# A change to a kernel

A Trainium2 kernel in raw Bass. Each change is traced through the code before it is run; then its result is given, and at the end why.

## The inputs

From the reference program:

~~~python
kernel_name = 'mk_early_fusion_d1_tok_img768_r4_040168'
~~~

The reference program's inputs, by name, type and shape:

~~~text
x: float32 [32, 3, 128, 128]
txt: float32 [32, 77, 192]
L0_tok_conv_w: float32 [192, 3, 16, 16]
L0_tok_conv_b: float32 [192]
L0_tok_pos_table: float32 [1024, 192]
L0_attn_w_norm1: float32 [192]
L0_attn_W_in: float32 [384, 192]
L0_attn_W_gate: float32 [384, 192]
L0_attn_W_xproj: float32 [128, 384]
L0_attn_W_dt: float32 [384, 96]
L0_attn_b_dt: float32 [384]
L0_attn_A_log: float32 [384, 16]
L0_attn_D_skip: float32 [384]
L0_attn_W_out: float32 [192, 384]
L0_attn_w_ffn_norm: float32 [192]
L0_attn_W_up: float32 [512, 192]
L0_attn_W_gate_ffn: float32 [512, 192]
L0_attn_W_down: float32 [192, 512]
L0_ffn_ln1_g: float32 [192]
L0_ffn_ln1_b: float32 [192]
L0_ffn_in_w: float32 [576, 192]
L0_ffn_in_b: float32 [576]
L0_ffn_out_w: float32 [192, 192]
L0_ffn_out_b: float32 [192]
L0_ffn_mlp_w1: float32 [192, 768]
L0_ffn_mlp_b1: float32 [768]
L0_ffn_mlp_w2: float32 [768, 192]
L0_ffn_mlp_b2: float32 [192]
L0_ffn_ln2_g: float32 [192]
L0_ffn_ln2_b: float32 [192]
L0_ffn_gate_w: float32 [4, 192]
L0_ffn_gate_b: float32 [4]
L0_ffn_exp_w1: float32 [4, 192, 768]
L0_ffn_exp_b1: float32 [4, 768]
L0_ffn_exp_w2: float32 [4, 768, 192]
L0_ffn_exp_b2: float32 [4, 192]
~~~

## The kernel

This version passes the check below. Parts that the changes do not touch are left out, as marked.

~~~python
import concourse.bass as bass
from concourse import mybir
from contextlib import ExitStack
ALU = mybir.AluOpType
ACT = mybir.ActivationFunctionType
AX = mybir.AxisListType
F32 = mybir.dt.float32
F32R = mybir.dt.float32r
B, C_IN, IMG, PATCH = 32, 3, 128, 16
SIDE = IMG // PATCH
NP, NTXT = SIDE * SIDE, 77
L = NP + NTXT
E = 192
E1 = E - 128
KC = C_IN * PATCH * PATCH // 128
GB = 4
G = B // GB
N = GB * L
CH = N // 2
TILES = [(t, min(128, N - t)) for t in range(0, N, 128)]
NT = len(TILES)
DI, S, R = 384, 16, 96
MD = DI // 128
HF = 512
MF = HF // 128
H, HD = 12, E // 12
HP = 64
MH = H * HP // 128
LE = L + 1
HID, NEXP = 768, 4
MM = HID // 128
EW = 2 * HID + MM * E
UPE = MM * 2
NU = NEXP * MM * 2
LH = [(0, 71), (71, 70)]
VW = HD + 1
# ... lines 37 to 43 stand in the diff
                  ("alog", MD * S), ("dsk", MD), ("mb1", MM), ("eb1", NEXP * MM), ("qlo", 1), ("klo", 1)):
    VEC[_name] = (sum(w for _, w in VEC.values()), _w)
VW_ALL = sum(w for _, w in VEC.values())
WEIGHTS = {"win": (2, DI), "wgate": (2, DI), "wxp": (MD, 128), "wdt": (1, DI), "wout": (MD, E),
# ... lines 48 to 78 stand in the diff
            decays = DECAYS[ex] if with_a else 0
            while decays and free(j, d):
                out.append(("dec", d))
                d, decays = d + 1, decays - 1
            for t in range(NT):
                out.append(("eout", ex * NT + t))
                for _ in range(-(-decays // (NT - t))):
                    while not free(j, d):
                        out.append(("scn", j))
# ... lines 88 to 93 stand in the diff
        out = [("dec", 0)]
        for j in range(STEPS + 2):
            out += ([("dec", j + 1)] if j + 1 < STEPS else []) + [("scn", j)]
        return out
    b, want = [], []
    def add(items, steps):
# ... lines 100 to 109 stand in the diff
        return [("S", 4 * q + i) for i in range(4)]
    def scores_t(q):
        return [("nm", q)] + [("S2", 4 * q + i) for i in range(4)]
# ... lines 113 to 140 left out
    for item, n in zip(b, want):
# ... lines 142 to 147 left out
        for _ in range(n):
# ... lines 149 to 158 left out
        self.sem, self.per = sem, per
    def at(self, g, k=None):
        return g * self.per + (self.per if k is None else k)
class Chain:
    def __init__(self, signal, eng):
        self.rises, self.eng, self.k, self.g = signal, eng, 0, 0
    def begin(self, g):
        self.g, self.k = g, 0
    def link(self, ins):
        self.k += 1
        ins.then_inc(self.rises.sem, 1)
        self.eng.wait_ge(self.rises.sem, self.rises.at(self.g, self.k))
    def end(self):
        assert self.k == self.rises.per, self.k
def early_fusion_program(nc, dram, out):
    tokens = nc.dram_tensor("tokens", (B, L, E), F32, kind="Internal").ap()
    with ExitStack() as ctx:
        def sb(name, *shape, dtype=F32):
            return ctx.enter_context(nc.sbuf_tensor(name, list(shape), dtype))
# ... lines 178 to 181 left out
        W = {n: sb("w_" + n, 128, *WEIGHTS[n]) for n in ORDER}
# ... lines 183 to 192 left out
        h0 = sb("h0", 128, NT, E)
        xa = sb("xa", 128, NT, E)
        hn = sb("hn", 128, NT, E)
        acc2 = sb("acc2", 128, NT, E)
        hT = sb("hT", 128, 2, N)
        xmT = sb("xmT", 128, 2, N)
# ... lines 199 to 208 left out
        gs = sb("gs", 128, 5, NT * NEXP)
        gr = sb("gr", 128, 2, NT, NEXP * NEXP)
        gm = sb("gm", 128, 3, NT)
        comb = sb("comb", 128, NT, NEXP)
        cv = sb("cv", 128, 2, E)
# ... lines 214 to 219 stand in the diff
        dt = cut(scan_mem, MD * N, MD, N)
        acc = cut(scan_mem, 2 * MD * N, MD, N)
        abar = cut(scan_mem, 3 * MD * N, NABAR, NPAD)
        cl = cut(scan_mem, 3 * MD * N, MD, N)
        ring = cut(scan_mem, 3 * MD * N + NABAR * NPAD, NRING, NPAD)
        bc = cut(scan_mem, 3 * MD * N + (NABAR + NRING) * NPAD, NBC, 2 * N)
        XPR, CVR = 4, 4
# ... lines 227 to 229 left out
        cvs = cut(scan_mem, o, CVR, E)
        posb = scan_mem[:, o + CVR * E:o + (CVR + 1) * E]
        convb = scan_mem[:, o + (CVR + 1) * E:o + (CVR + 2) * E]
        place0 = cut(ffn_mem, 0, MH, 128)
# ... lines 234 to 240 stand in the diff
        def V(name, i=0, rows=128):
            return vec[0:rows, VEC[name][0] + i:VEC[name][0] + i + 1]
# ... lines 243 to 252 left out
        s_norm, s_tr, e_tr = norms("normalised", NT), norms("transposed", 2), norms("transposed_evac", 4)
# ... lines 254 to 256 left out
        s_dtp, s_dtc, s_dtx = signal("dt_done", 6), signal("dt_clamped", 6), signal("dt_linear", 6)
# ... lines 258 to 263 left out
        s_wo, e_wo, s_x1 = signal("wout_done", NT), signal("wout_evac", NT), signal("x1_again", 1)
        s_h0w = signal("h0_plus_x2", 1)
        s_gu, s_tg, e_gu = signal("gate_up_done", 8), signal("ffn_tanh", 8), signal("gate_up_evac", 8)
        s_wd, e_wd = signal("down_done", NT), signal("down_evac", NT)
# ... lines 268 to 282 left out
        s_e1, e_e1 = signal("expert1_done", NU), signal("expert1_evac", NU)
        s_e2, e_e2 = signal("expert2_done", NEXP * NT), signal("expert2_evac", NEXP * NT)
        s_ew = [signal(f"expert_weights_in_{r}", 16 * NEXP // 2) for r in range(2)]
# ... lines 286 to 292 stand in the diff
        def padded(view):
            return view.rearrange("p (b l) -> p b l", b=GB)[:, :, 1:LP]
        def tok(view):
            return view.rearrange("p (b l) -> p b l", b=GB)
        def chunk(c):
            return slice(CH * c, CH * c + CH)
        def expert(ex):
            return cut(ew[:, ex % 2, :], 0, 2, HID), cut(ew[:, ex % 2, :], 2 * HID, MM, E)
# ... lines 301 to 305 left out
        def _(sp):
# ... lines 307 to 310 left out
            for dst, n in ((cw, "cw"), (posb, "pos"), (convb, "cb")):
                sp.dma_start(dst, dram[n]).then_inc(s_cc.sem, 16)
# ... lines 313 to 342 left out
            def rows(g, states, first):
                for s in states:
                    if s == 0:
                        sp.wait_ge(e_xpj.sem, e_xpj.at(g))
                    if s >= NROW:
                        sp.wait_ge(s_bc.sem, s_bc.at(g, s - NROW + 1))
                    elif not first:
                        sp.wait_ge(s_bc.sem, s_bc.at(g - 1))
                    row = brows[32 * (s % NROW):32 * (s % NROW) + 1, :]
                    sp.dma_start(row[:, 0:N], xd[R + s:R + s + 1, :]).then_inc(s_row[s % NROW].sem, 16)
                    sp.dma_start(row[:, N:2 * N], xd[R + S + s:R + S + s + 1, :]).then_inc(s_row[s % NROW].sem, 16)
            def store(g):
                for t, (t0, nr) in enumerate(TILES):
                    sp.wait_ge(e_e2.sem, e_e2.at(g, (NEXP - 1) * NT + t + 1))
                    sp.dma_start(out[g, t0:t0 + nr, :], acc2[0:nr, t, :]).then_inc(s_out.sem, 16)
            def expert_weights(ex, used_by=None, outputs=0):
                if used_by is not None:
                    sp.wait_ge(s_e2.sem, s_e2.at(used_by, outputs))
                sp.dma_start(ew[:, ex % 2, :], dram["ew"][ex, :, :]).then_inc(s_ew[ex % 2].sem, 16)
            def group(g, first, e=None):
                load(g, first)
                rows(g, range(NROW), first)
                if e is None:
# ... lines 366 to 379 stand in the diff
            group(1, False)
            with sp.Fori(2, G) as g:
                group(g, False, g - 2)
            for ex in (2, 3):
                expert_weights(ex, G - 2, (ex - 1) * NT)
# ... lines 385 to 390 left out
            sp.wait_ge(s_out.sem, s_out.at(G - 1))
        @block.tensor
        def _(pe):
            mm = nc.tensor.matmul
            def transposes(g, k, bank):
                for t, (t0, rows) in enumerate(TILES):
                    if k != 3:
                        pe.wait_ge(s_norm[k].sem, s_norm[k].at(g, t + 1))
                    src = xa if k in (3, 4) else hn
                    hold(pe, "pe")
                    bank0 = P[:, bank, t0:t0 + rows] if t < 4 else P[:, bank + 2, 0:rows]
                    bank1 = P[0:E1, bank + 1, t0:t0 + rows] if t < 4 else P[0:E1, bank + 2, 64:64 + rows]
                    nc.tensor.transpose(bank0, src[0:rows, t, 0:128], ident[0:rows, 0:rows])
# ... lines 404 to 424 stand in the diff
                            pe.wait_ge(e_tr[0].sem, e_tr[0].at(a))
                        if k >= 2:
                            pe.wait_ge(e_z.sem, e_z.at(a, k - 1))
                        k2(P[:, 4 + 2 * (k % 2), 0:CH], W["win"], m, c)
                        k2(P[:, 5 + 2 * (k % 2), 0:CH], W["wgate"], m, c).then_inc(s_zg.sem, 1)
                    elif kind == "xp":
                        if k == 0:
                            pe.wait_ge(e_z.sem, e_z.at(a))
                        for kt in range(MD):
                            last = mm(P[:, 4 + k, 0:CH], W["wxp"][:, kt, :], zu[:, kt, chunk(k)],
                                      start=(kt == 0), stop=(kt == MD - 1))
                        last.then_inc(s_xpj.sem, 1)
                    elif kind == "dt":
# ... lines 438 to 440 left out
                        if k >= 4:
                            pe.wait_ge(s_dtc.sem, s_dtc.at(a, k - 3))
                            pe.wait_ge(s_dtx.sem, s_dtx.at(a, k - 3))
                        mm(P[:, 4 + k % 4, 0:CH], W["wdt"][0:R, 0, 128 * m:128 * m + 128], xd[0:R, chunk(c)],
                           start=True, stop=True).then_inc(s_dtp.sem, 1)
# ... lines 446 to 461 stand in the diff
                        if t == 0:
                            pe.wait_ge(e_e1.sem, e_e1.at(e, UPE * ex + UPE))
                        if k >= 2:
                            pe.wait_ge(e_e2.sem, e_e2.at(e, k - 1))
                        for kt in range(MM):
                            last = mm(P[0:rows, 2 + k % 2, 0:E], ge[:, kt, t0:t0 + rows],
                                      expert(ex)[1][:, kt, :], start=(kt == 0), stop=(kt == MM - 1))
                        last.then_inc(s_e2.sem, 1)
# ... lines 470 to 479 left out
                        pe.wait_ge(e_S2.sem, e_S2.at(g, 4 * pb + pr - 3))
                return 2 * (x % 2)
# ... lines 482 to 508 stand in the diff
                            pe.wait_ge(e_tr[2].sem, e_tr[2].at(b))
                        if k == 2 * MH:
# ... lines 511 to 514 left out
                        k2(P[:, 4 + k % 4, 0:CH], W[w], m, c, k1=E1 + 1).then_inc(s_qk.sem, 1)
# ... lines 516 to 526 left out
                    elif kind == "S":
# ... lines 528 to 533 left out
                        for a, m, c in unit_heads(hg):
                            r = slice(HP * a, HP * a + HP)
                            last = mm(P[0:n, bank + a, LE * c:LE * c + LE], qr[r, m, sample % 2, q0:q0 + n],
                                      kr[r, m, sample % 2, :], start=True, stop=True)
                        last.then_inc(s_S.sem, 1)
                    elif kind == "nm":
# ... lines 540 to 542 left out
                        for q, (q0, n) in enumerate(LH):
                            hold(pe, "pe")
                            last = nc.tensor.transpose(P[0:2 * H, 4, q0:q0 + n],
# ... lines 546 to 553 left out
                        for m in range(MH):
                            last = mm(P[:, 6 + m // 3, LE * (m % 3):LE * (m % 3) + LE], place[:, m, :], mT[:, :],
# ... lines 556 to 611 left out
                    elif kind == "gate":
                        pe.wait_ge(e_tr[4].sem, e_tr[4].at(b))
                        for t, (t0, rows) in enumerate(TILES):
                            dst = P[0:rows, 4, NEXP * t:NEXP * t + NEXP]
                            mm(dst, xmT[:, 0, t0:t0 + rows], W["gw"][:, 0, :], start=True, stop=False)
                            last = mm(dst, xmT[0:E1 + 1, 1, t0:t0 + rows], W["gw"][0:E1 + 1, 1, :],
# ... lines 618 to 620 left out
                        for t, (t0, rows) in enumerate(TILES):
                            dst = P[0:NEXP, 5, t0:t0 + rows] if t < 4 else P[0:NEXP, 6, 0:rows]
                            last = nc.tensor.transpose(dst, comb[0:rows, t, :], ident[0:rows, 0:rows])
                            if t in (3, 4):
                                last.then_inc(s_cbT.sem, 1)
                    elif kind == "b2":
                        t0, rows = TILES[k]
# ... lines 628 to 638 left out
            for p in range(NPAIR):
# ... lines 640 to 642 left out
                for kt in range(KC):
                    last = mm(P[:, p % 4, 0:E], xp[:, p % XPR, kt, :], cw[:, kt, :],
                              start=(kt == 0), stop=(kt == KC - 1))
                last.then_inc(s_conv.sem, 1)
# ... lines 647 to 657 stand in the diff
            pe.wait_ge(e_b2.sem, e_b2.at(0))
# ... lines 659 to 675 stand in the diff
            def A(out_, in_, func, **k):
                return nc.scalar.activation(out_, in_, func, **k)
            def evac_transposed(g, k, bank, dst, scale=None, bias=None):
                parts = [(0, P[:, bank, 0:512], dst[:, 0, 0:512], 0, 128),
                         (0, P[0:E1, bank + 1, 0:512], dst[0:E1, 1, 0:512], 1, E1),
                         (1, P[:, bank + 2, 0:N - 512], dst[:, 0, 512:N], 0, 128),
                         (1, P[0:E1, bank + 2, 64:64 + N - 512], dst[0:E1, 1, 512:N], 1, E1)]
                for late, src, d, slab, rows in parts:
                    act.wait_ge(s_tr[k].sem, s_tr[k].at(g, 1 + late))
                    kw = {}
                    if scale:
                        kw["scale"] = V(scale, slab, rows)
                    if bias:
                        kw["bias"] = V(bias, slab, rows)
                    A(d, src, ACT.Identity, **kw).then_inc(e_tr[k].sem, 1)
            def decay(g, k):
                state, m = divmod(k, MD)
                if k == 0:
                    act.wait_ge(s_rst.sem, s_rst.at(g))
                if k >= NABAR:
# ... lines 696 to 706 stand in the diff
                        A(zu[:, m, chunk(c)], P[:, 5 + 2 * (k % 2), 0:CH], ACT.Tanh, scale=0.5
                          ).then_inc(s_tanh.sem, 1)
                    elif kind == "xp":
                        act.wait_ge(s_xpj.sem, s_xpj.at(a, k + 1))
                        A(xd[:, chunk(k)], P[:, 4 + k, 0:CH], ACT.Copy).then_inc(e_xpj.sem, 1)
                    elif kind == "dt":
                        m, c = divmod(k, 2)
                        act.wait_ge(s_dtp.sem, s_dtp.at(a, k + 1))
                        act.wait_ge(s_dtc.sem, s_dtc.at(a, k + 1))
                        A(dt[:, m, chunk(c)], P[:, 4 + k % 4, 0:CH], ACT.Identity, bias=V("bdt", m)
                          ).then_inc(s_dtx.sem, 1)
                    elif kind == "dtend":
                        chain.link(A(cl[:, :, :], cl[:, :, :], ACT.Exp))
                        A(cl[:, :, :], cl[:, :, :], ACT.Ln, bias=1.0).then_inc(s_sp.sem, 1)
                        chain.end()
                    elif kind == "dec":
                        decay(a, k)
                    elif kind == "act":
                        ex, r = divmod(k, UPE)
                        m, c = divmod(r, 2)
# ... lines 727 to 745 stand in the diff
                        if k == 2 * MH:
                            act.wait_ge(s_S2.sem, s_S2.at(b, 8))
                        A(dst[:, m, :, 0:L], P[:, 4 + k % 4, 0:CH].rearrange("p (s l) -> p s l", s=2), ACT.Identity
# ... lines 749 to 759 left out
                    elif kind == "nm":
                        act.wait_ge(s_mt.sem, s_mt.at(b, k + 1))
                        A(mT[:, 0:L], P[0:2 * H, 4, 0:L], ACT.Copy).then_inc(e_mt.sem, 1)
                    elif kind == "S2":
# ... lines 764 to 770 left out
                        dst = pT[0:n, kh * H + 6 * hg:kh * H + 6 * hg + 6, :].rearrange("p (a c) l -> p a c l", a=2)
                        src = P[0:n, bank:bank + 2, 0:3 * LE].rearrange("p a (c l) -> p a c l", l=LE)
                        A(dst, src[:, :, :, 0:L], ACT.Exp).then_inc(e_S2.sem, 1)
                    elif kind == "cT":
                        act.wait_ge(s_cT.sem, s_cT.at(b, k + 1))
                        A(hT[:, 0, k * L:k * L + L], P[:, 4, 0:L], ACT.Copy).then_inc(e_cT.sem, 1)
                        A(hT[0:E1, 1, k * L:k * L + L], P[0:E1, 4, 256:256 + L], ACT.Copy).then_inc(e_cT.sem, 1)
# ... lines 778 to 782 left out
                    elif kind == "gate":
                        act.wait_ge(s_mx.sem, s_mx.at(b))
                        A(gs[:, 2, :], gs[:, 1, :], ACT.Exp).then_inc(s_ex.sem, 1)
            act.wait_ge(s_w.sem, 16 * (len(ORDER) + 6))
# ... lines 787 to 802 stand in the diff
            chain_a, chain_b = Chain(c_dve_a, dve), Chain(c_dve_b, dve)
            def moments(src, g, k, chain):
                mv = mvs[k > 0]
                for t, (t0, rows) in enumerate(TILES):
                    ins = T.bn_stats(stats[0:rows, t, :], src[0:rows, t, :])
                chain.link(ins)
                hold(dve, "dve")
                for t, (t0, rows) in enumerate(TILES):
                    ins = T.bn_aggr(mv[0:rows, t, :], stats[0:rows, t, :])
                ins.then_inc(s_mv[k].sem, 1)
                dve.wait_ge(s_sc[k].sem, s_sc[k].at(g))
            def scaled(dst, src, k, col, t, centre=True):
                rows = TILES[t][1]
                s = sms[k > 0][0:rows, col, t:t + 1]
                if centre:
# ... lines 818 to 827 stand in the diff
                if j == 0:
                    dve.wait_ge(s_rst.sem, s_rst.at(g))
# ... lines 830 to 832 left out
                if j >= NRING:
                    dve.wait_ge(s_add.sem, s_add.at(g, j - NRING + 1))
                T.tensor_tensor(padded(ring[:, j % NRING, :]), tok(zu[:, m, :]), tok(bc[:, s % NBC, 0:N]),
                                ALU.mult).then_inc(s_bx.sem, 1)
            def scan(g, j):
# ... lines 838 to 840 left out
                T.tensor_tensor_scan(v, abar[:, j % NABAR, :], v, 0.0, ALU.mult, ALU.add).then_inc(s_h.sem, 1)
            def hc(g, j):
# ... lines 843 to 845 left out
                T.tensor_tensor(v, v, tok(bc[:, s % NBC, N:2 * N]), ALU.mult).then_inc(s_hc.sem, 1)
            def scan_step(g, k):
                if k < STEPS:
                    bx(g, k)
                if 1 <= k <= STEPS:
# ... lines 851 to 864 stand in the diff
                        v = zu[:, m, chunk(c)]
                        T.scalar_tensor_tensor(out=v, in0=v, scalar=1.0, in1=P[:, 4 + 2 * (k % 2), 0:CH],
                                               op0=ALU.add, op1=ALU.mult).then_inc(e_z.sem, 1)
                    elif kind == "dt":
                        m, c = divmod(k, 2)
                        dve.wait_ge(s_dtp.sem, s_dtp.at(a, k + 1))
                        T.tensor_scalar(cl[:, m, chunk(c)], P[:, 4 + k % 4, 0:CH], V("bdt", m), SPC,
                                        ALU.add, ALU.min).then_inc(s_dtc.sem, 1)
                    elif kind == "dtend":
                        dve.wait_ge(s_sp.sem, s_sp.at(a))
                        dve.wait_ge(s_dtx.sem, s_dtx.at(a))
# ... lines 876 to 883 left out
                        T.tensor_tensor(zu[:, :, :], zu[:, :, :], dt[:, :, :], ALU.mult).then_inc(s_u.sem, 1)
# ... lines 885 to 887 left out
                    elif kind == "eout":
                        ex, t = divmod(k, NT)
# ... lines 890 to 898 left out
            def gates(g):
                link = chain_b.link
# ... lines 901 to 912 left out
                for x in range(NEXP):
# ... lines 914 to 916 left out
                    ins = T.tensor_tensor(gr[:, 1, :, cols], l3, lx, ALU.is_equal)
# ... lines 918 to 932 left out
                T.tensor_copy(combT[:, 0:512], P[0:NEXP, 5, 0:512]).then_inc(e_cbT.sem, 1)
                dve.wait_ge(s_cbT.sem, s_cbT.at(g, 2))
# ... lines 935 to 973 stand in the diff
                        v = dst[:, m, :, 0:L]
                        T.scalar_tensor_tensor(out=v, in0=v.bitcast(F32), scalar=V(low),
                                               in1=P[:, 4 + k % 4, 0:CH].rearrange("p (s l) -> p s l", s=2),
                                               op0=ALU.mult, op1=ALU.add).then_inc(e_qk.sem, 1)
# ... lines 978 to 980 left out
                    elif kind == "S":
# ... lines 982 to 986 left out
                        dst = mf[0:n, q, :].rearrange("p (m a) -> p a m", a=2)[:, :, 3 * hg:3 * hg + 3]
                        src = P[0:n, bank:bank + 2, 0:3 * LE].rearrange("p a (c l) -> p a c l", l=LE)[:, :, :, 0:L]
                        T.tensor_reduce(dst, src, AX.X, ALU.max, negate=True).then_inc(e_S.sem, 1)
# ... lines 990 to 1026 left out
            def project(g, after_b):
                if after_b is not None:
                    dve.wait_ge(s_x5b.sem, s_x5b.at(after_b))
                for t in range(NT):
                    ins = scaled(xa, h0n, 0, 2, t)
# ... lines 1032 to 1036 left out
                for t, (t0, rows) in enumerate(TILES):
                    ins = T.tensor_tensor(h0[0:rows, t, :], h0n[0:rows, t, :], xa[0:rows, t, :], ALU.add)
                ins.then_inc(s_h0w.sem, 1)
# ... lines 1040 to 1048 left out
            for ins in (T.tensor_scalar(W["win"][:], W["win"][:], 0.5, None, ALU.mult),
                        T.tensor_scalar(W["wup"][:], W["wup"][:], 0.5, None, ALU.mult),
# ... lines 1051 to 1056 left out
                ins.then_inc(s_setup.sem, 1)
            for mv in mvs:
                T.memset(mv[:], 1.0)
            dve.wait_ge(s_negA.sem, 1)
# ... lines 1061 to 1079 stand in the diff
            chain_a, chain_b = Chain(c_pool_a, pool), Chain(c_pool_b, pool)
            def scales(g, k, link):
                mv, sm = mvs[k > 0], sms[k > 0]
                def power(dst, src):
                    return Q.tensor_tensor(sm[:, dst, :], sm[:, src, :], half[:], ALU.pow)
                pool.wait_ge(s_mv[k].sem, s_mv[k].at(g))
                mean, var = mv[:, :, 0], mv[:, :, 1]
                if k == 1:
                    link(Q.tensor_tensor(sm[:, 0, :], mean, mean, ALU.mult))
                    link(Q.tensor_tensor(sm[:, 0, :], sm[:, 0, :], var, ALU.add))
                    hold(pool, "pool")
                    link(Q.tensor_scalar(sm[:, 1, :], sm[:, 0, :], 1e-6, None, ALU.add))
                    power(2, 1).then_inc(s_sc[k].sem, 1)
                    return
                hold(pool, "pool")
                link(Q.tensor_scalar(sm[:, 1, :], var, 1e-5, None, ALU.add))
                if k == 3:
                    power(2, 1).then_inc(s_sc[k].sem, 1)
                    return
                link(power(2, 1))
                link(Q.tensor_tensor(sm[:, 3, :], var, sm[:, 2, :], ALU.mult))
                link(Q.tensor_tensor(sm[:, 4, :], sm[:, 3, :], sm[:, 2, :], ALU.mult))
                hold(pool, "pool")
                link(Q.tensor_scalar(sm[:, 3, :], sm[:, 4, :], 1e-6 if k == 0 else 1e-5, None, ALU.add))
                link(power(5, 3))
                Q.tensor_tensor(sm[:, 6, :], sm[:, 2, :], sm[:, 5, :], ALU.mult).then_inc(s_sc[k].sem, 1)
            def broadcast(g, s):
                slot = s_row[s % NROW]
                pool.wait_ge(slot.sem, slot.at(g, 32 * (s // NROW + 1)))
                if s >= NBC:
                    pool.wait_ge(s_hc.sem, s_hc.at(g, MD * (s - NBC + 1)))
                    pool.wait_ge(s_add.sem, s_add.at(g, MD * (s - NBC + 1)))
# ... lines 1112 to 1115 left out
                Q.partition_broadcast(bc[:, s % NBC, :], brows[r:r + 1, :]).then_inc(s_bc.sem, 1)
                pool.wait_ge(s_bc.sem, s_bc.at(g, s + 1))
            def scan_step(g, kind, k):
# ... lines 1119 to 1122 left out
                elif kind == "scn" and k >= 2:
# ... lines 1124 to 1127 left out
                        pool.wait_ge(s_add.sem, s_add.at(g, j - MD + 1))
                    y = tok(acc[:, m, :])
# ... lines 1130 to 1144 stand in the diff
                    elif kind == "norm":
                        scales(b, k, chain_b.link)
# ... lines 1147 to 1152 left out
                    elif kind == "tr" and k == 3:
                        for t, (t0, rows) in enumerate(TILES):
                            pool.wait_ge(e_ow.sem, e_ow.at(b, t + 1))
                            Q.tensor_tensor(hn[0:rows, t, :], xa[0:rows, t, :], mb2[0:rows, :], ALU.add
# ... lines 1157 to 1169 stand in the diff
    def tiles(a, m=None):
        k = -(-a.shape[0] // 128)
# ... lines 1172 to 1184 left out
    A, F = "L0_attn_", "L0_ffn_"
# ... lines 1186 to 1210 left out
         "wup": tiles(w[A + "W_up"].T), "wdn": tiles(w[A + "W_down"].T),
# ... lines 1212 to 1236 left out
~~~

## The check

Each version is built for the chip and then run in the instruction-level simulator with its race detector on. The run must end, and the outputs must be finite and agree with the reference within bounds. A version can fail by a data race, a semaphore race, a deadlock, NaN or inf, wrong values, a read of memory that it has not written, or a refusal by the build. The simulator fills memory that was never written with NaN and refuses most reads of bytes that still belong to an earlier tile.

## Change 1, to the kernel above

~~~diff
--- before.py
+++ after.py
@@ -37,7 +37,7 @@
 LP = L + 1
 NPAD = GB * LP
 STEPS = S * MD
-NABAR, NRING, NBC, NROW = 6, 5, 2, 4
+NABAR, NRING, NBC, NROW = 5, 5, 2, 4
 SPC = 30.0
 VEC = {}
 for _name, _w in (("w1n", 2), ("wfn", 2), ("g1", 2), ("b1", 2), ("g2", 2), ("b2", 2), ("bdt", MD),
@@ -48,31 +48,28 @@
            "wgf": (2, HF), "wup": (2, HF), "wdn": (MF, E), "wq": (2, H * HP), "wk": (2, H * HP),
            "wv": (2, E), "wo": (2, E), "mw1": (2, HID), "mw2": (MM, E), "gw": (2, NEXP)}
 ORDER = list(WEIGHTS)
-AT = [0, 1, 2, 4, 5, 6, 8, 9, 10, 10, 10, 10, 10, 11, 11, 11, 11]
-DECAYS = [0, 10, 10, 6]
-def expert_bank(k):
-    return k % 2 if k < UPE else (0, 1, 4, 5, 6, 7)[(k - UPE) % 6]
+AT = [0, 3, 5, 6, 7, 9, 10, 11, 13, 14, 15, 16, 17, 18, 19, 20, 21]
+AT_HEAD = [22, 25] + [27 + u for u in range(8)] + [36, 37, 37, 38, 38] + [40, 44]
+DECAYS = [0, 0, 0, 0]
 def free(j, d):
     return d < STEPS and (d < NABAR or d - j < NABAR - 1)
-def first_phase(with_a, with_e):
+def first_phase(with_a, with_b, with_e):
     a = [("norm", 0), ("tr", 0)] + [("z", u) for u in range(2 * MD)] + [("xp", c) for c in range(2)]
     a += [("dt", u) for u in range(2 * MD)] + [("dtend", 0)]
+    b = [("norm", 1), ("tr", 1)] + [("gu", u) for u in range(2 * MF)] + [("dn", t) for t in range(NT)]
+    b += [("norm", 2), ("tr", 2)]
+    beside = (list(zip(AT, a)) if with_a else []) + (list(zip(AT_HEAD, b)) if with_b else [])
     if not with_e:
-        return a, 0, 0
-    out, j, d, k = [("mm", 0), ("mm", 1)], 0, 0, 0
+        return [item for _, item in beside], 0, 0
+    out, j, d = [("mm", 0), ("mm", 1)], 0, 0
     for u in range(NU):
         ex, r = divmod(u, UPE)
         out.append(("act", u))
-        if u + 2 < UPE + 2:
+        if u + 2 < NU:
             out.append(("mm", u + 2))
-        elif u + 6 < NU:
-            out.append(("mm", u + 6))
-        while with_a and k < len(a) and AT[k] == u:
-            out.append(a[k])
-            k += 1
-        if u == UPE - 1:
-            out += [("mm", v) for v in range(UPE + 2, UPE + 6)]
-        if with_a and ex >= 2 and r % 2 == 1 and j < d:
+        while beside and beside[0][0] == u:
+            out.append(beside.pop(0)[1])
+        if r % 2 == 1 and j < d:
             out.append(("scn", j))
             j += 1
         if r == UPE - 1:
@@ -88,6 +85,7 @@
                         j += 1
                     out.append(("dec", d))
                     d, decays = d + 1, decays - 1
+    assert not beside
     return out, j, d
 def second_phase(with_b, with_s, j=0, d=0):
     if not with_b:
@@ -100,10 +98,6 @@
         for n, it in enumerate(items):
             b.append(it)
             want.append(steps * (n + 1) // len(items) - steps * n // len(items))
-    add([("norm", 1), ("tr", 1)], 0)
-    add([("gu", u) for u in range(2 * MF)], 8)
-    add([("dn", t) for t in range(NT)], 1)
-    add([("norm", 2), ("tr", 2)], 0)
     add([("qk", u) for u in range(2 * MH)], 5)
     add([("v", u) for u in range(4)], 1)
     def scores(q):
@@ -214,6 +208,7 @@
         brows = sb("brows", 128, 2 * N)
         scan_mem = sb("scan_mem", 128, 3 * MD * N + NABAR * NPAD + NRING * NPAD + NBC * 2 * N)
         ffn_mem = sb("ffn_mem", 128, MM * N + 4 * H * VW)
+        ge_mem = sb("ge_mem", 128, MM * N)
         def cut(mem, at, n, width):
             return mem[:, at:at + n * width].rearrange("p (a b) -> p a b", a=n)
         zu = cut(scan_mem, 0, MD, N)
@@ -234,7 +229,7 @@
         gf = cut(ffn_mem, 0, MF, N)
         pT = cut(ffn_mem, 0, 2 * H, L)
         g1 = cut(ffn_mem, 0, MM, N)
-        ge = cut(ffn_mem, 0, MM, N)
+        ge = cut(ge_mem, 0, MM, N)
         vaug = cut(ffn_mem, MM * N, 4, H * VW)
         combT = ffn_mem[0:NEXP, MM * N:MM * N + N]
         P = ctx.enter_context(nc.psum_tensor("P", [128, 8, 512], F32))
@@ -286,7 +281,7 @@
         c_dve_a, c_dve_b, c_act = signal("dve_chain_a", 3), signal("dve_chain_b", 33), signal("act_chain", 1)
         c_pool_a, c_pool_b = signal("pool_chain_a", 6), signal("pool_chain_b", 10)
         SETUP = 14
-        BEGUN = first_phase(True, True)[1:]
+        BEGUN = first_phase(True, True, True)[1:]
         NPAIR = B // 2
         def hold(eng, name):
             eng.sem_inc(s_past[name].sem, 1)
@@ -366,14 +361,11 @@
                     rows(g, range(NROW, S), first)
                     return
                 expert_weights(2, e, NT)
-                rows(g, range(NROW, NROW + 1), first)
                 expert_weights(3, e, 2 * NT)
-                rows(g, range(NROW + 1, NROW + 3), first)
                 expert_weights(0, e, 3 * NT)
-                rows(g, range(NROW + 3, NROW + 5), first)
                 store(e)
                 expert_weights(1, e, 4 * NT)
-                rows(g, range(NROW + 5, S), first)
+                rows(g, range(NROW, S), first)
             expert_weights(0)
             expert_weights(1)
             group(0, True)
@@ -404,21 +396,42 @@
                     last = nc.tensor.transpose(bank1, src[0:rows, t, 128:E], ident[0:rows, 0:rows])
                     if t in (3, 4):
                         last.then_inc(s_tr[k].sem, 1)
-            def tile_out(g, t, lhs, rhs, done, freed, slabs):
+            def tile_out(g, t, lhs, rhs, done, freed, slabs, bank0=0):
                 t0, rows = TILES[t]
                 if t >= 4:
                     pe.wait_ge(freed.sem, freed.at(g, t - 3))
                 for j, (kt, kr_) in enumerate(slabs):
-                    last = mm(P[0:rows, t % 4, 0:E], lhs[0:kr_, kt, t0:t0 + rows], rhs[0:kr_, kt, :],
+                    last = mm(P[0:rows, bank0 + t % 4, 0:E], lhs[0:kr_, kt, t0:t0 + rows], rhs[0:kr_, kt, :],
                               start=(j == 0), stop=(j == len(slabs) - 1))
                 last.then_inc(done.sem, 1)
             def k2(bank, w, m, c, src=hT, k1=E1):
                 mm(bank, w[:, 0, 128 * m:128 * m + 128], src[:, 0, chunk(c)], start=True, stop=False)
                 return mm(bank, w[0:k1, 1, 128 * m:128 * m + 128], src[0:k1, 1, chunk(c)], start=False, stop=True)
-            def phase_one(a, e):
-                for kind, k in first_phase(a is not None, e is not None)[0]:
-                    if kind == "tr":
+            def phase_one(a, b, e):
+                for kind, k in first_phase(a is not None, b is not None, e is not None)[0]:
+                    if kind == "tr" and k == 0:
                         transposes(a, 0, 4)
+                    elif kind == "tr":
+                        if k == 1:
+                            pe.wait_ge(e_wo.sem, e_wo.at(b))
+                            if a is not None:
+                                pe.wait_ge(s_dtc.sem, s_dtc.at(a))
+                                pe.wait_ge(s_dtx.sem, s_dtx.at(a))
+                        else:
+                            pe.wait_ge(e_wd.sem, e_wd.at(b))
+                        transposes(b, k, 4)
+                    elif kind == "gu":
+                        m, c = divmod(k, 2)
+                        if k == 0:
+                            pe.wait_ge(e_tr[1].sem, e_tr[1].at(b))
+                        if k >= 2:
+                            pe.wait_ge(e_gu.sem, e_gu.at(b, k - 1))
+                        k2(P[:, 4 + 2 * (k % 2), 0:CH], W["wgf"], m, c)
+                        k2(P[:, 5 + 2 * (k % 2), 0:CH], W["wup"], m, c).then_inc(s_gu.sem, 1)
+                    elif kind == "dn":
+                        if k == 0:
+                            pe.wait_ge(e_gu.sem, e_gu.at(b))
+                        tile_out(b, k, gf, W["wdn"], s_wd, e_wd, [(j, 128) for j in range(MF)], 4)
                     elif kind == "z":
                         m, c = divmod(k, 2)
                         if k == 0:
@@ -446,16 +459,11 @@
                     elif kind == "mm":
                         ex, r = divmod(k, UPE)
                         m, c = divmod(r, 2)
-                        if k >= UPE + 6:
-                            pe.wait_ge(e_e1.sem, e_e1.at(e, k - 5))
-                        elif k < UPE + 2 and k >= 2:
+                        if k >= 2:
                             pe.wait_ge(e_e1.sem, e_e1.at(e, k - 1))
-                        elif k == UPE + 2 and a is not None:
-                            pe.wait_ge(s_dtc.sem, s_dtc.at(a))
-                            pe.wait_ge(s_dtx.sem, s_dtx.at(a))
                         if r == 0:
                             pe.wait_ge(s_ew[ex % 2].sem, s_ew[ex % 2].at(e, 16 * (ex // 2 + 1)))
-                        k2(P[:, expert_bank(k), 0:CH], expert(ex)[0], m, c, xmT).then_inc(s_e1.sem, 1)
+                        k2(P[:, k % 2, 0:CH], expert(ex)[0], m, c, xmT).then_inc(s_e1.sem, 1)
                     elif kind == "eout":
                         ex, t = divmod(k, NT)
                         t0, rows = TILES[t]
@@ -482,27 +490,11 @@
             def phase_two(b, s, begun=(0, 0)):
                 for kind, k in second_phase(b is not None, s is not None, *begun):
                     if kind == "tr":
-                        if k == 1:
-                            pe.wait_ge(e_wo.sem, e_wo.at(b))
-                        elif k == 2:
-                            pe.wait_ge(e_wd.sem, e_wd.at(b))
-                        elif k == 3:
+                        if k == 3:
                             pe.wait_ge(e_ow.sem, e_ow.at(b))
                         elif k == 4:
                             pe.wait_ge(e_m2.sem, e_m2.at(b))
                         transposes(b, k, 0)
-                    elif kind == "gu":
-                        m, c = divmod(k, 2)
-                        if k == 0:
-                            pe.wait_ge(e_tr[1].sem, e_tr[1].at(b))
-                        if k >= 2:
-                            pe.wait_ge(e_gu.sem, e_gu.at(b, k - 1))
-                        k2(P[:, 4 + 2 * (k % 2), 0:CH], W["wgf"], m, c)
-                        k2(P[:, 5 + 2 * (k % 2), 0:CH], W["wup"], m, c).then_inc(s_gu.sem, 1)
-                    elif kind == "dn":
-                        if k == 0:
-                            pe.wait_ge(e_gu.sem, e_gu.at(b))
-                        tile_out(b, k, gf, W["wdn"], s_wd, e_wd, [(j, 128) for j in range(MF)])
                     elif kind == "qk":
                         c, _, m, _, w = q_or_k(k)
                         if k == 0:
@@ -647,11 +639,11 @@
             pe.wait_ge(s_w.sem, 16 * (len(ORDER) + 6))
             pe.wait_ge(s_setup.sem, SETUP)
             pe.wait_ge(e_conv.sem, NPAIR)
-            phase_one(0, None)
+            phase_one(0, None, None)
             phase_two(None, 0)
             project(0)
             pe.wait_ge(e_wo.sem, e_wo.at(0))
-            phase_one(1, None)
+            phase_one(1, 0, None)
             pe.wait_ge(s_dtc.sem, s_dtc.at(1))
             pe.wait_ge(s_dtx.sem, s_dtx.at(1))
             phase_two(0, 1)
@@ -659,17 +651,17 @@
             project(1)
             with pe.Fori(2, G) as g:
                 pe.wait_ge(e_wo.sem, e_wo.at(g - 1))
-                phase_one(g, g - 2)
+                phase_one(g, g - 1, g - 2)
                 pe.wait_ge(e_e2.sem, e_e2.at(g - 2))
                 phase_two(g - 1, g, BEGUN)
                 pe.wait_ge(e_b2.sem, e_b2.at(g - 1))
                 project(g)
             pe.wait_ge(e_wo.sem, e_wo.at(G - 1))
-            phase_one(None, G - 2)
+            phase_one(None, G - 1, G - 2)
             pe.wait_ge(e_e2.sem, e_e2.at(G - 2))
             phase_two(G - 1, None)
             pe.wait_ge(e_b2.sem, e_b2.at(G - 1))
-            phase_one(None, G - 1)
+            phase_one(None, None, G - 1)
         @block.scalar
         def _(act):
             chain = Chain(c_act, act)
@@ -696,11 +688,18 @@
                     act.wait_ge(s_h.sem, s_h.at(g, k - NABAR + 1))
                 A(padded(abar[:, k % NABAR, :]), tok(dt[:, m, :]), ACT.Exp,
                   scale=negA[:, m * S + state:m * S + state + 1]).then_inc(s_ab.sem, 1)
-            def phase_one(a, e):
-                for kind, k in first_phase(a is not None, e is not None)[0]:
-                    if kind == "tr":
+            def phase_one(a, b, e):
+                for kind, k in first_phase(a is not None, b is not None, e is not None)[0]:
+                    if kind == "tr" and k == 0:
                         chain.begin(a)
                         evac_transposed(a, 0, 4, hT, "w1n")
+                    elif kind == "tr":
+                        evac_transposed(b, k, 4, hT, *(("wfn",), ("g1", "b1"))[k - 1])
+                    elif kind == "gu":
+                        m, c = divmod(k, 2)
+                        act.wait_ge(s_gu.sem, s_gu.at(b, k + 1))
+                        A(gf[:, m, chunk(c)], P[:, 4 + 2 * (k % 2), 0:CH], ACT.Tanh, scale=0.5
+                          ).then_inc(s_tg.sem, 1)
                     elif kind == "z":
                         m, c = divmod(k, 2)
                         act.wait_ge(s_zg.sem, s_zg.at(a, k + 1))
@@ -727,19 +726,14 @@
                         act.wait_ge(s_e1.sem, s_e1.at(e, k + 1))
                         if ex and r == 0:
                             act.wait_ge(s_e2.sem, s_e2.at(e, ex * NT))
-                        A(ge[:, m, chunk(c)], P[:, expert_bank(k), 0:CH], ACT.Gelu, bias=V("eb1", ex * MM + m)
+                        A(ge[:, m, chunk(c)], P[:, k % 2, 0:CH], ACT.Gelu, bias=V("eb1", ex * MM + m)
                           ).then_inc(e_e1.sem, 1)
             def phase_two(b, s, begun=(0, 0)):
                 for kind, k in second_phase(b is not None, s is not None, *begun):
                     if kind == "dec":
                         decay(s, k)
                     elif kind == "tr":
-                        evac_transposed(b, k, 0, xmT if k == 4 else hT, *((), ("wfn",), ("g1", "b1"), (), ("g2", "b2"))[k])
-                    elif kind == "gu":
-                        m, c = divmod(k, 2)
-                        act.wait_ge(s_gu.sem, s_gu.at(b, k + 1))
-                        A(gf[:, m, chunk(c)], P[:, 4 + 2 * (k % 2), 0:CH], ACT.Tanh, scale=0.5
-                          ).then_inc(s_tg.sem, 1)
+                        evac_transposed(b, k, 0, *((hT,), (xmT, "g2", "b2"))[k - 3])
                     elif kind == "qk":
                         c, dst, m, _, _ = q_or_k(k)
                         act.wait_ge(s_qk.sem, s_qk.at(b, k + 1))
@@ -787,16 +781,16 @@
             A(negA[:], vec[:, VEC["alog"][0]:VEC["alog"][0] + MD * S], ACT.Exp).then_inc(s_negA.sem, 1)
             act.wait_ge(s_negA.sem, 2)
             act.wait_ge(s_setup.sem, SETUP)
-            phase_one(0, None)
+            phase_one(0, None, None)
             phase_two(None, 0)
-            phase_one(1, None)
+            phase_one(1, 0, None)
             phase_two(0, 1)
             with act.Fori(2, G) as g:
-                phase_one(g, g - 2)
+                phase_one(g, g - 1, g - 2)
                 phase_two(g - 1, g, BEGUN)
-            phase_one(None, G - 2)
+            phase_one(None, G - 1, G - 2)
             phase_two(G - 1, None)
-            phase_one(None, G - 1)
+            phase_one(None, None, G - 1)
         @block.vector
         def _(dve):
             T = nc.vector
@@ -818,10 +812,10 @@
                     return T.tensor_scalar(dst[0:rows, t, :], src[0:rows, t, :], mvs[k > 0][0:rows, t, 0:1], s,
                                            ALU.subtract, ALU.mult)
                 return T.tensor_scalar(dst[0:rows, t, :], src[0:rows, t, :], s, None, ALU.mult)
-            def plus_psum(g, t, dst, done, evac):
+            def plus_psum(g, t, dst, done, evac, bank0=0):
                 rows = TILES[t][1]
                 dve.wait_ge(done.sem, done.at(g, t + 1))
-                T.tensor_tensor(dst[0:rows, t, :], dst[0:rows, t, :], P[0:rows, t % 4, 0:E], ALU.add
+                T.tensor_tensor(dst[0:rows, t, :], dst[0:rows, t, :], P[0:rows, bank0 + t % 4, 0:E], ALU.add
                                 ).then_inc(evac.sem, 1)
             def bx(g, j):
                 s, m = divmod(j, MD)
@@ -851,14 +845,40 @@
                     scan(g, k - 1)
                 if k >= 2:
                     hc(g, k - 2)
-            def phase_one(a, e):
-                for kind, k in first_phase(a is not None, e is not None)[0]:
-                    if kind == "norm":
+            def phase_one(a, b, e):
+                link = chain_b.link
+                if b is not None:
+                    chain_b.begin(b)
+                for kind, k in first_phase(a is not None, b is not None, e is not None)[0]:
+                    if kind == "norm" and k == 0:
                         chain_a.begin(a)
                         dve.wait_ge(s_h0.sem, s_h0.at(a))
                         moments(h0n, a, 0, chain_a)
                         for t in range(NT):
                             scaled(hn, h0n, 0, 6, t).then_inc(s_norm[0].sem, 1)
+                    elif kind == "norm" and k == 1:
+                        moments(xa, b, 1, chain_b)
+                        for t in range(NT):
+                            scaled(hn, xa, 1, 2, t, centre=False).then_inc(s_norm[1].sem, 1)
+                    elif kind == "norm" and k == 2:
+                        dve.wait_ge(e_wd.sem, e_wd.at(b))
+                        moments(h0, b, 2, chain_b)
+                        for t in range(NT):
+                            scaled(hn, h0, 2, 6, t).then_inc(s_norm[2].sem, 1)
+                        for t in range(NT):
+                            ins = scaled(xa, h0, 2, 2, t)
+                        link(ins)
+                    elif kind == "gu":
+                        m, c = divmod(k, 2)
+                        dve.wait_ge(s_tg.sem, s_tg.at(b, k + 1))
+                        v = gf[:, m, chunk(c)]
+                        link(T.scalar_tensor_tensor(out=v, in0=v, scalar=1.0, in1=P[:, 4 + 2 * (k % 2), 0:CH],
+                                                    op0=ALU.add, op1=ALU.mult))
+                        T.tensor_tensor(v, v, P[:, 5 + 2 * (k % 2), 0:CH], ALU.mult).then_inc(e_gu.sem, 1)
+                    elif kind == "dn":
+                        if k == 0:
+                            dve.wait_ge(s_h0w.sem, s_h0w.at(b))
+                        plus_psum(b, k, h0, s_wd, e_wd, 4)
                     elif kind == "z":
                         m, c = divmod(k, 2)
                         dve.wait_ge(s_tanh.sem, s_tanh.at(a, k + 1))
@@ -935,39 +955,14 @@
                 T.tensor_copy(combT[:, 512:N], P[0:NEXP, 6, 0:N - 512]).then_inc(e_cbT.sem, 1)
             def phase_two(b, s, begun=(0, 0)):
                 link = chain_b.link
-                if b is not None:
-                    chain_b.begin(b)
                 for kind, k in second_phase(b is not None, s is not None, *begun):
                     if kind == "scn":
                         scan_step(s, k)
-                    elif kind == "norm" and k == 1:
-                        moments(xa, b, 1, chain_b)
-                        for t in range(NT):
-                            scaled(hn, xa, 1, 2, t, centre=False).then_inc(s_norm[1].sem, 1)
-                    elif kind == "norm" and k == 2:
-                        dve.wait_ge(e_wd.sem, e_wd.at(b))
-                        moments(h0, b, 2, chain_b)
-                        for t in range(NT):
-                            scaled(hn, h0, 2, 6, t).then_inc(s_norm[2].sem, 1)
-                        for t in range(NT):
-                            ins = scaled(xa, h0, 2, 2, t)
-                        link(ins)
                     elif kind == "norm" and k == 3:
                         dve.wait_ge(e_m2.sem, e_m2.at(b))
                         moments(hn, b, 3, chain_b)
                         for t in range(NT):
                             scaled(xa, hn, 3, 2, t).then_inc(s_norm[4].sem, 1)
-                    elif kind == "gu":
-                        m, c = divmod(k, 2)
-                        dve.wait_ge(s_tg.sem, s_tg.at(b, k + 1))
-                        v = gf[:, m, chunk(c)]
-                        link(T.scalar_tensor_tensor(out=v, in0=v, scalar=1.0, in1=P[:, 4 + 2 * (k % 2), 0:CH],
-                                                    op0=ALU.add, op1=ALU.mult))
-                        T.tensor_tensor(v, v, P[:, 5 + 2 * (k % 2), 0:CH], ALU.mult).then_inc(e_gu.sem, 1)
-                    elif kind == "dn":
-                        if k == 0:
-                            dve.wait_ge(s_h0w.sem, s_h0w.at(b))
-                        plus_psum(b, k, h0, s_wd, e_wd)
                     elif kind == "qk":
                         c, dst, m, low, _ = q_or_k(k)
                         dve.wait_ge(s_hi.sem, s_hi.at(b, k + 1))
@@ -1061,19 +1056,19 @@
             T.tensor_scalar(negA[:], negA[:], -1.0, None, ALU.mult).then_inc(s_negA.sem, 1)
             dve.wait_ge(s_setup.sem, SETUP)
             dve.wait_ge(s_negA.sem, 2)
-            phase_one(0, None)
+            phase_one(0, None, None)
             phase_two(None, 0)
             project(0, None)
-            phase_one(1, None)
+            phase_one(1, 0, None)
             phase_two(0, 1)
             project(1, 0)
             with dve.Fori(2, G) as g:
-                phase_one(g, g - 2)
+                phase_one(g, g - 1, g - 2)
                 phase_two(g - 1, g, BEGUN)
                 project(g, g - 1)
-            phase_one(None, G - 2)
+            phase_one(None, G - 1, G - 2)
             phase_two(G - 1, None)
-            phase_one(None, G - 1)
+            phase_one(None, None, G - 1)
         @block.gpsimd
         def _(pool):
             Q = nc.gpsimd
@@ -1130,15 +1125,17 @@
                     Q.tensor_tensor(y, y, padded(ring[:, j % NRING, :]), ALU.add).then_inc(s_add.sem, 1)
                     if m == MD - 1 and state + NBC < S:
                         broadcast(g, state + NBC)
-            def phase_one(a, with_e):
-                chain_a.begin(a)
-                scales(a, 0, chain_a.link)
-                for kind, k in first_phase(True, with_e)[0]:
-                    if kind in ("dec", "scn"):
+            def phase_one(a, b, e):
+                if a is not None:
+                    chain_a.begin(a)
+                if b is not None:
+                    chain_b.begin(b)
+                for kind, k in first_phase(a is not None, b is not None, e is not None)[0]:
+                    if kind == "norm":
+                        scales(b if k else a, k, (chain_b if k else chain_a).link)
+                    elif kind in ("dec", "scn"):
                         scan_step(a, kind, k)
             def phase_two(b, s, first_b, begun=(0, 0)):
-                if b is not None:
-                    chain_b.begin(b)
                 for kind, k in second_phase(b is not None, s is not None, *begun):
                     if kind in ("dec", "scn"):
                         scan_step(s, kind, k)
@@ -1157,13 +1154,14 @@
                                             ).then_inc(s_x5b.sem, 1)
             pool.wait_ge(s_setup.sem, SETUP)
             pool.wait_ge(s_negA.sem, 2)
-            phase_one(0, False)
+            phase_one(0, None, None)
             phase_two(None, 0, True)
-            phase_one(1, False)
+            phase_one(1, 0, None)
             phase_two(0, 1, True)
             with pool.Fori(2, G) as g:
-                phase_one(g, True)
+                phase_one(g, g - 1, g - 2)
                 phase_two(g - 1, g, False, BEGUN)
+            phase_one(None, G - 1, G - 2)
             phase_two(G - 1, None, False)
 def layouts(np, i):
     f = lambda a: np.ascontiguousarray(np.asarray(a, np.float32))
~~~

### Trace

**Step 1, hunks in order.**
- `NABAR` goes 6 → 5. This touches `abar`'s slot count, `ring` and `bc` offsets, the `scan_mem` size and `free`.
- `AT`, `AT_HEAD`, `DECAYS` and `first_phase`: the FFN of group b joins phase one. `expert_bank` is removed.
- `second_phase` loses norm 1/2, tr 1/2, gu and dn.
- `ge_mem` is new and `ge` moves into it.
- `BEGUN` takes three arguments.
- SP: rows from `NROW` on move behind the weight loads and `store(e)`.
- PE: `tile_out` gains `bank0`. tr 1/2, gu and dn move into phase one on banks 4 to 7. `mm` uses banks `k % 2`.
- ACT, DVE and Pool receive the same moves. `chain_b.begin` moves to phase one. Pool gains `phase_one(None, G - 1, G - 2)`.

**Step 2, the schedule list.** N = 4·141 = 564, so NT = 5; UPE = 12, NU = 48. List `a` has 2+6+2+6+1 = 17 items and `AT` has 17. List `b` has 2+8+5+2 = 17, and `AT_HEAD` has 2+8+5+2 = 17. Entries never decrease, and `AT` ends at 21 before 22, so `while beside and beside[0][0] == u` pops every item by u = 44. `assert not beside` holds. With `DECAYS` all zero, `d` stays 0, so no dec or scn is emitted and `BEGUN` = (0, 0), the default already used by `phase_two(0, 1)`.

**Step 3, does the second phase still cover 48 steps?** The removed `add` lines carried weights of 8 and 1. The consuming loop and any draining tail are left out. The old default call started at (0, 0) and the old loop call started ahead, so the left-out code handled two different remainders. This stays open on unseen lines.

**Step 4, `NABAR` = 5.** `cl` needs 3·564 = 1692 words and `abar` has 5·568 = 2840, so `cl` stays below `ring`. `decay` waits `s_h.at(g, k - NABAR + 1)`. Scan index d−5 is issued in scn d−4, which needs j > d−4, that is d−j < 4, exactly `d - j < NABAR - 1`. Slot reuse and order agree.

**Step 5, expert matmul banks.** At u = 0 the list is mm 0, mm 1, act 0, mm 2. mm 2 writes bank 0 after `e_e1.at(e, 1)`, which act 0 raises. Middle trip: mm 13 after act 11 waits for 12, raised by act 11. Last: mm 47 comes after act 45 and waits for 46. eout stays on banks 2 and 3, with `e_e2.at(e, k - 1)` from k = 2. The removed `s_dtc`/`s_dtx` wait guarded mm on banks 4 to 7, which mm no longer touches.

**Step 6, banks 4 to 7 shared by a and b.** Does tr 1 overwrite dt results? It waits `s_dtc.at(a)` and `s_dtx.at(a)`, both readers of dt. gu 0 writes 4, 5 after `e_tr[1].at(b)`; gu 1 writes 6, 7, whose reads have ended too; gu k ≥ 2 waits `e_gu.at(b, k - 1)`. ACT's read precedes `s_tg`, and DVE's second read raises `e_gu`. dn 0 waits all eight `e_gu`; dn 4 returns to bank 4 after `freed.at(g, 1)`. `plus_psum(b, k, h0, s_wd, e_wd, 4)` reads the same bank. tr 2 waits all `e_wd`, and qk 0 waits `e_tr[2].at(b)`. Bank 7 was last read under `e_wd`. No engine pair meets on a bank here.

**Step 7, `hT` and `hn`.** `hT` of a is read by z, then rewritten by ACT's tr 1 evacuation. That waits `s_tr[1]`, raised by a transpose behind the z matmuls; the Trainium skill (TensorE page) states matmuls complete in program order. The same holds for gu reads before tr 2. `hn`: norm 1 writes it after tr 0 of a read it; DVE has passed `s_tanh`, which follows `s_zg` and so tr 0. norm 2 writes it behind `e_wd`, after tr 1.

**Step 8, `gf`, `ge` and `xa`.** `gf` still lies at `ffn_mem` 0 while e's experts run; they read the separate `ge`, so there is no clash. `g1` and `pT` of the preceding group were read by PE before gu; ACT's write waits `s_gu`. `combT` starts at MM·N = 3384, past `gf`'s 2256 words. `ge` act 0 of the next group waits `s_e1`, raised behind the old eouts on PE; later experts wait `s_e2.at(e, ex * NT)`. Act writes all of `ge` before eout, which waits `UPE * ex + UPE`. `xa` of b is made by `project(b)`; the next norm 1 comes on the same queue after norm 0's chain waits, or after expert 0's eouts in the tail. norm 2 overwrites it after norm 1's own reads.

**Step 9, chains and small tiles.** Pool's chain b has 3 + 6 + 1 = 10 links, matching 10. DVE's links move in order and begin once per b. Where b is `None` no chain b begins and phase two has no b items. `sms[1]` is rewritten only after `s_mv[k]`, which DVE raises after its earlier reads on a strict FIFO queue. The tail `phase_one(None, G - 1, G - 2)` gives Pool norms 1 and 2; the final call without a or b has none.

**Step 10, deadlock through SP.** `rows(g, range(NROW))` needs `e_xpj`, raised by the xp items at u = 13 and 14, which need only experts 0 and 1. Expert 2 is first read by mm 24 at u = 22, and its load waits for 5 outputs, issued after u = 11. Expert 3, mm 36 at u = 34, waits for 10, issued after u = 23. Expert 0 waits for 15, `store(e)` for 20 evacuations, expert 1 for 20. None needs a scan. Row 4 needs a broadcast, and scans begin only in phase two, after which nothing earlier depends on it. Every other wait points backwards in the shared list.

**Step 11, evacuation arguments.** `((hT,), (xmT, "g2", "b2"))[k - 3]` gives `hT` for 3 and `xmT` for 4; `[k - 1]` gives `wfn`, then `g1`, `b1`. These match the old tuple. Operands on each engine are of the old kinds.

**Step 12, space.** The growth is 3384·4 − 568·4 = 11264 bytes per partition. Visible large tiles in words: weights 12232, four token tiles 3840, `hT` and `xmT` 2256, `scan_mem` 13012, `ffn_mem` 4200, `ge_mem` 3384, `brows` 1128, `ew` 5376. That makes 45428 words, 181712 bytes, against about 208 KiB usable (212992). Attention tiles, `xd`, `h0n` and small ones are declared in left-out lines and could take most of the rest. The total cannot be formed; the smaller `NABAR` gives some back.

**Step 13, forecast.** No race or cycle appears in the printed lines. The riskiest new access is tr 1 on banks 4 to 6 behind dt, closed by `pe.wait_ge(s_dtx.sem, s_dtx.at(a))` with its `s_dtc` partner. What remains is a tight SBUF and the unseen tail of `second_phase`. A pass is the likelier result, with a build refusal for space next.

Verdict before the run: it passes the check (chance of passing: 77 in 100).

### Result

The version passed the check.

## Why change 1 passed

A near version deadlocked:

~~~text
DeadlockException: Deadlock detected!
simulate(): machine quiescent with 15 timeline(s) still parked — deadlock:
  Core 0: PE waits for SP, SP waits for PL, PL waits for DVE, DVE waits for ACT, ACT waits for PE.
  The program has branches, so an instruction said to be still to come may never run.
  Core 0: PE is stuck at I-2067 (Matmult, kernel.py:411): expert_weights_in_1 (Sem216) is 16 and must be >= 32. SP I-316 (DMACopy, kernel.py:356) would add 16, but comes 3 instructions after I-311, where SP is stuck; 4 more instructions would add to it.
[cut]
~~~

From that version to this one:

~~~diff
--- before.py
+++ after.py
@@ -362,12 +362,9 @@
                     return
                 expert_weights(2, e, NT)
-                rows(g, range(NROW, NROW + 1), first)
                 expert_weights(3, e, 2 * NT)
-                rows(g, range(NROW + 1, NROW + 3), first)
                 expert_weights(0, e, 3 * NT)
-                rows(g, range(NROW + 3, NROW + 5), first)
                 store(e)
                 expert_weights(1, e, 4 * NT)
-                rows(g, range(NROW + 5, S), first)
+                rows(g, range(NROW, S), first)
             expert_weights(0)
             expert_weights(1)
~~~

With `DECAYS = [0, 0, 0, 0]`, the list of phase one holds no `dec` or `scn`, so the scan begins only in phase two, after all 48 expert units. SP must therefore not wait for this group's scan progress before the loads of experts 2 and 3.

Row 4 waits `s_bc.at(g, 1)`, the first broadcast of that group. The near version placed `rows(g, range(NROW, NROW + 1), first)` between the loads of experts 2 and 3. Its PE stopped at `expert_weights_in_1` 16 of 32, which is expert 3's wait, `16 * (ex // 2 + 1)`. SP was stuck three instructions before that load, waiting for Pool; the only wait on a Pool semaphore between the loads of experts 2 and 3 is row 4's `s_bc`. Pool waited for DVE, DVE for ACT, ACT for PE. The printed lines show the pair: Pool waits in norm 2's `scales` for `s_mv`, and DVE stands before that at gu 7, waiting for `s_tg`.

The passing version loads 2, 3, 0, stores, loads 1, and only then runs `rows(g, range(NROW, S), first)`. The loads wait only on expert outputs 5, 10, 15 and 20, and the store on their evacuations.

The original kernel kept the interleaving safely because `DECAYS = [0, 10, 10, 6]` put scan work inside the expert phase. The rule, that an in-order queue must not wait on work behind its own later load, comes from the code and the message.

The trace in hindsight. Step 10 decided it: "Row 4 needs a broadcast, and scans begin only in phase two", with no load waiting on a scan. The near run shows that cycle once row 4 stands before expert 3's load.



Step 3 rested on the left-out end of `second_phase`, step 12 on undeclared tiles and step 10 on the left-out `load`. The pass settles the drain of all 48 steps and the space doubt for the build and simulator. The bank and buffer orders of steps 6 to 8 also ran without a reported race; a chip run is not run.

To carry over. When scan work is moved out of a phase, check each row-load wait on the DMA-issuing queue that stands before a weight load this phase needs: its producer must still run before that load is required.
